# A change to a kernel

A Trainium2 kernel in Tile. Each change is traced through the code before it is run; then its result is given, and at the end why.

## The inputs

From the reference program:

~~~python
kernel_name = 'mk_seq_preln_d1_jaxref_r4_3aadac'
_drawn_inputs = setup_inputs
def setup_inputs(seed: int=0):
    np.random.seed(seed)
    _w = jnp.asarray
    def _L0_attn_setup():
        import jax, jax.numpy as jnp
        import numpy as np
        B, S, D = (4, 256, 512)
        H, G = (16, 2)
        HD = D // H
        def rotate_half(x):
            x1, x2 = (x[..., :x.shape[-1] // 2], x[..., x.shape[-1] // 2:])
            return jnp.concatenate([-x2, x1], axis=-1)
        key = jax.random.key(seed)
        ks = jax.random.split(key, 9)
        scale = 0.02
        return {'x': jax.random.normal(ks[0], (B, S, D), jnp.float32), 'wq': jax.random.normal(ks[1], (D, D), jnp.float32) * scale, 'bq': jnp.zeros((D,), jnp.float32), 'wk': jax.random.normal(ks[2], (D, G * HD), jnp.float32) * scale, 'bk': jnp.zeros((G * HD,), jnp.float32), 'wv': jax.random.normal(ks[3], (D, G * HD), jnp.float32) * scale, 'bv': jnp.zeros((G * HD,), jnp.float32), 'wo': jax.random.normal(ks[4], (D, D), jnp.float32) * scale, 'bo': jnp.zeros((D,), jnp.float32)}
    _L0_attn_in = _L0_attn_setup()
    def _L0_ffn_setup():
        import jax, jax.numpy as jnp
        import numpy as np
        E4M3_MAX = 448.0
        def _quant_e4m3(t):
            amax = jnp.max(jnp.abs(t)).astype(jnp.float32)
            scale = jnp.maximum(amax / E4M3_MAX, 1e-12)
            fp8 = (t.astype(jnp.float32) / scale).astype(jnp.float8_e4m3fn)
            return (fp8, scale)
        def _scaled_mm(a_fp8, b_fp8, sa, sb):
            acc = jnp.matmul(a_fp8.astype(jnp.float32), b_fp8.astype(jnp.float32))
            return (acc * (sa * sb)).astype(jnp.bfloat16)
        key = jax.random.key(seed)
        k1, k2 = jax.random.split(key)
        x = jax.random.normal(k1, (4, 512, 512), dtype=jnp.bfloat16)
        weight = (jax.random.normal(k2, (512, 512), dtype=jnp.bfloat16) * 0.02).astype(jnp.bfloat16)
        return {'x': x, 'weight': weight}
    _L0_ffn_in = _L0_ffn_setup()
    _d = {'L0_attn_x': _L0_attn_in['x'], 'L0_attn_wq': _L0_attn_in['wq'], 'L0_attn_bq': _L0_attn_in['bq'], 'L0_attn_wk': _L0_attn_in['wk'], 'L0_attn_bk': _L0_attn_in['bk'], 'L0_attn_wv': _L0_attn_in['wv'], 'L0_attn_bv': _L0_attn_in['bv'], 'L0_attn_wo': _L0_attn_in['wo'], 'L0_attn_bo': _L0_attn_in['bo'], 'L0_ffn_weight': _L0_ffn_in['weight']}
    _x0 = _d['L0_attn_x']
    _d['L0_attn_x'] = jax.random.normal(jax.random.fold_in(jax.random.key(seed), 1), (2, 2048, 512), dtype=_x0.dtype)
    del _x0
    return _d
def setup_inputs(seed=0):
    import zlib
    import numpy as np
    out = dict(_drawn_inputs(seed))
    spreads = {'L0_attn_bq': (0.0, 0.8),
     'L0_attn_bk': (0.0, 0.8),
     'L0_attn_bv': (0.0, 0.1),
     'L0_attn_bo': (0.0, 0.1)}
    factors = {'L0_attn_wq': 8.0, 'L0_attn_wk': 8.0, 'L0_attn_wv': 8.0}
    for name, (base, spread) in spreads.items():
        noise = np.random.default_rng([zlib.crc32(name.encode()), seed]).standard_normal(out[name].shape)
        drawn = base * np.exp(spread * noise) if base else spread * noise
        out[name] = jnp.asarray(drawn.astype(out[name].dtype))
    for name, factor in factors.items():
        out[name] = (out[name] * factor).astype(out[name].dtype)
    return out
~~~

## The kernel

This version passes the check below. Lines that stand in the diff are not repeated here, as marked.

~~~python
from contextlib import ExitStack
import concourse.bass as bass
import concourse.tile as tile
from concourse import bass_isa, mybir
from concourse._compat import with_exitstack
from concourse.masks import make_identity
F32 = mybir.dt.float32
F32R = mybir.dt.float32r
BF16 = mybir.dt.bfloat16
U32 = mybir.dt.uint32
AF = mybir.ActivationFunctionType
ALU = mybir.AluOpType
AX = mybir.AxisListType
P = 128
HEADS = 16
GROUPS = 2
HD = 32
TB = 512
NT = TB // P
EPS = 1e-5
E4M3_MAX = 448.0
@with_exitstack
def preln_attn_fp8_ffn_kernel(
    ctx: ExitStack,
    tc: tile.TileContext,
    x: bass.AP,
    wq: bass.AP,
    bq: bass.AP,
    wk: bass.AP,
    bk: bass.AP,
    wv: bass.AP,
    bv: bass.AP,
    wo: bass.AP,
    bo: bass.AP,
    w_ffn: bass.AP,
    cos_t: bass.AP,
    sin_t: bass.AP,
    rot_t: bass.AP,
    out: bass.AP,
):
    nc = tc.nc
    B, S, D = x.shape
    NB = S // TB
    NTS = S // P
    NKB = S // TB
    DC = D // P
    NBLK = B * NB
    QUADS = HEADS // 4
    KD = GROUPS * HD
    SCALE = 1.0 / HD
# ... lines 51 to 66 stand in the diff
    dram = ctx.enter_context(tc.tile_pool(name="dram", bufs=1, space=bass.MemoryType.DRAM))
    ps_t = ctx.enter_context(tc.tile_pool(name="ps_t", bufs=1, space=bass.MemoryType.PSUM))
    ps_s = ctx.enter_context(tc.tile_pool(name="ps_s", bufs=2, space=bass.MemoryType.PSUM))
    ps_av = ctx.enter_context(tc.tile_pool(name="ps_av", bufs=1, space=bass.MemoryType.PSUM))
    ps_work = ctx.enter_context(tc.tile_pool(name="ps_work", bufs=1, space=bass.MemoryType.PSUM))
    def t2(name, dtype=F32):
        return w2.tile([P, TB], dtype, tag="w2", name=name)
    spread = [0]
    def bank(name, dtype=F32):
        shape = [P, TB * 4 // mybir.dt.size(dtype)] if dtype != F32 else [P, TB]
        if attending[0]:
            return ps_work.tile(shape, dtype, tag="work", name=name)
        if name[:2] in ("pk", "pq"):
            pool, tag = (ps_av, "av") if name[1] == "k" else (ps_work, "work")
            return pool.tile(shape, dtype, tag=tag, name=name)
        spread[0] += 1
        return ps_t.tile(shape, dtype, tag="EO"[spread[0] % 2], name=name)
    x_in = x.rearrange("b (n t p) d -> (b n) p t d", t=NT, p=P)
    y_out = out.rearrange("b (n t p) d -> (b n) p t d", t=NT, p=P)
    def load_x(n, name):
        t = xpool.tile([P, NT, D], F32, tag="x", name=f"x_{name}_{n}")
        nc.sync.dma_start(t, x_in[n])
        return t
    x_kv = {0: load_x(0, "kv")}
    wkv_sb = const.tile([P, DC, 2 * KD], F32, tag="wkv", name="wkv_sb")
    nc.scalar.dma_start(wkv_sb[:, :, :KD], wk.rearrange("(c p) n -> p c n", p=P))
    nc.scalar.dma_start(wkv_sb[:, :, KD:], wv.rearrange("(c p) n -> p c n", p=P))
    bkv_sb = const.tile([2 * KD, 1], F32, tag="bkv", name="bkv_sb")
    bq_sb = const.tile([P, DC], F32, tag="bq", name="bq_sb")
    with nc.allow_non_contiguous_dma(reason="biases onto partitions"):
        nc.scalar.dma_start(bkv_sb[:KD], bk.rearrange("(p o) -> p o", o=1))
        nc.scalar.dma_start(bkv_sb[KD:], bv.rearrange("(p o) -> p o", o=1))
    rot_sb = const.tile([P, P], F32, tag="rot", name="rot_sb")
    nc.scalar.dma_start(rot_sb, rot_t)
    attending = [False]
    def load_tables(n):
        blk = n % NB
        if attending[0]:
            csb = cs.tile([P, 2, TB], F32, tag="cs", name=f"cs_{n}")
        else:
            csb = papool.tile([P, 2, TB], F32, tag="pa", name=f"cs_{n}")
        nc.sync.dma_start(csb[:, 0, :], cos_t[:, blk * TB : (blk + 1) * TB])
        nc.sync.dma_start(csb[:, 1, :], sin_t[:, blk * TB : (blk + 1) * TB])
        return csb
    tables = {0: load_tables(0)}
    x_kv[1] = load_x(1, "kv")
    wq_sb = const.tile([P, DC, D], F32, tag="wq", name="wq_sb")
    nc.scalar.dma_start(wq_sb, wq.rearrange("(c p) n -> p c n", p=P))
    with nc.allow_non_contiguous_dma(reason="biases onto partitions"):
        nc.scalar.dma_start(bq_sb, bq.rearrange("(c p) -> p c", p=P))
    tables[1] = load_tables(1)
    x_kv[2] = load_x(2, "kv")
    wo_sb = const.tile([P, DC, D], F32, tag="wo", name="wo_sb")
    bo_sb = const.tile([P, D], F32, tag="bo", name="bo_sb")
    ident = const.tile([P, P], F32, tag="ident", name="ident")
    make_identity(nc, ident)
    ident_bf = const.tile([P, P], BF16, tag="ident_bf", name="ident_bf")
    nc.vector.tensor_copy(ident_bf, ident)
    neg_half = const.tile([P, NT], F32, tag="neg_half", name="neg_half")
    nc.gpsimd.memset(neg_half, -0.5)
    ones = const.tile([P, HD], F32, tag="ones", name="ones")
    nc.gpsimd.memset(ones, 1.0)
    sel = const.tile([P, 4, P], F32R, tag="sel", name="sel")
    nc.gpsimd.memset(sel.bitcast(F32), 0.0)
    for j in range(4):
        nc.gpsimd.memset(sel[j * HD : j * HD + 2, j, :].bitcast(F32), -1.0)
    mrow = const.tile([P, HB], F32R, tag="mrow", name="mrow")
    nc.gpsimd.memset(mrow.bitcast(F32), 0.0)
    def layernorm_stats(src, mean, rstd, name, tiles=range(NT)):
# ... lines 136 to 145 stand in the diff
        nc.vector.tensor_copy(mean[:, at], mv[:, at, 0])
        nc.gpsimd.tensor_tensor(rstd[:, at], var[:, at], neg_half[:, at], ALU.pow)
    def quantized_scale(amax, scale, inv, name):
        across = bank(f"across_{name}")
        nc.tensor.transpose(across[:1, :P], amax, ident)
        whole = small.tile([1, 1], F32, tag="whole", name=f"whole_{name}")
        nc.vector.tensor_reduce(whole, across[:1, :P], AX.X, ALU.max)
        down = bank(f"down_{name}")
        nc.tensor.matmul(down[:, :1], sel[:1, 0, :].bitcast(F32), whole, start=True, stop=True)
        nc.vector.tensor_scalar(scale, down[:, :1], -1.0 / E4M3_MAX, 1e-12, ALU.mult, ALU.max)
        nc.vector.reciprocal(inv, scale)
    def round_e4m3(dst, v, magic):
        nc.vector.tensor_scalar(
# ... lines 159 to 164 stand in the diff
        hi = t2(f"hi_{name}", F32R)
        lo = t2(f"lo_{name}", F32R)
        nc.scalar.copy(hi[:rows], src)
        nc.gpsimd.tensor_tensor(lo[:rows], src, hi[:rows].bitcast(F32), ALU.subtract)
        return hi, lo
    mean1 = const.tile([P, NBLK, NT], F32, tag="mean1", name="mean1")
    rstd1 = const.tile([P, NBLK, NT], F32, tag="rstd1", name="rstd1")
    def normalized(n, xt, xnT, name):
        def normalize(i):
            if attending[0]:
                xn = t2(f"xn_{name}_{i}")
            else:
                xn = ppool.tile([P, 2, TB], F32, tag="p", name=f"xn_{name}_{i}")[:, 0, :]
            nc.vector.tensor_scalar(
                xn,
                xt[:, i, :],
                mean1[:, n, i : i + 1],
                rstd1[:, n, i : i + 1],
                ALU.subtract,
# ... lines 184 to 209 stand in the diff
    def rope(dst, q, u, rows, csb):
        nc.gpsimd.tensor_tensor(q[:rows], q[:rows], csb[:rows, 0, :], ALU.mult)
        nc.gpsimd.tensor_tensor(dst, u[:rows], q[:rows], ALU.add)
    stacked = {
        what: keys.tile([P, GROUPS, S], F32R, tag=what, name=what) for what in ("kS", "dkS")
    }
    halves_far = {
        (what, b): dram.tile([KD, 2, S], F32, tag=f"{what}_far_{b}", name=f"{what}_far_{b}")
        for what in ("kS", "dkS")
        for b in range(B)
    }
    vX = {}
    kx = const.tile([KD, BACK + TB], F32, tag="kx", name="kx")
    def stack(dst, src):
        for r, part in enumerate(src):
            nc.sync.dma_start(dst(slice(r * HD, (r + 1) * HD)).bitcast(F32), part)
    def fetch_keys(what, b, g):
        far = halves_far[what, b]
        stack(
            lambda rows: stacked[what][rows, g, :],
            [far[g * HD : (g + 1) * HD, h, :] for h in (0, 0, 1, 1)],
        )
    xnT_far = {
        n: dram.tile([P, DC, TB], F32, tag=f"xnT_far_{n}", name=f"xnT_far_{n}")
        for n in range(1, NBLK)
    }
    def load_xnT(n):
        t = xpool.tile([P, DC, TB], F32, tag="x", name=f"xnT_q_{n}")
        nc.sync.dma_start(t, xnT_far[n])
        return t
# ... lines 240 to 246 stand in the diff
        if b not in vX:
            vX[b] = wide.tile([P, NTS, GROUPS, HD], F32, tag="vX", name=f"vX_{b}", bufs=2)
        pk = bank(f"pk_{n}")
        yield from product(pk, lambda c: wkv_sb[:, c, :], lambda c: xnT[:, c, :])
        if blk == 0:
            nc.gpsimd.memset(kx[:, :BACK], 0.0)
        else:
# ... lines 254 to 262 stand in the diff
        nc.scalar.copy(
            vX[b][:, blk * NT : (blk + 1) * NT, :, :].rearrange("p i g d -> p i (g d)"),
# ... lines 265 to 273 stand in the diff
                src = t2(f"dk_{n}")[:KD]
                nc.gpsimd.tensor_tensor(src, kx[:, BACK:], kx[:, :TB], ALU.subtract)
            far = halves_far[what, b]
            for h, part in enumerate(halves(src, KD, f"{what}_{n}")):
                nc.sync.dma_start(far[:, h, cols], part[:KD].bitcast(F32))
            if b == 0:
                far = far.rearrange("(g d) h t -> d h g t", g=GROUPS)
                stack(
# ... lines 282 to 288 stand in the diff
        for m in range(QUADS):
            pq = bank(f"pq_{n}_{m}")
            yield from product(
                pq, lambda c, m=m: wq_sb[:, c, m * P : (m + 1) * P], lambda c: xnT[:, c, :]
# ... lines 293 to 302 stand in the diff
    def stack_queries(k):
        n, quad = quads[k]
        hi, lo = halves(q_raw.pop((n, quad)), P, f"q_{n}_{quad}")
        qst[k] = wide.tile([P, 4, TB], F32R, tag="qst", name=f"qst_{k}", bufs=2)
        far = dram.tile([P, 2, TB], F32, tag=f"q_far_{k % 2}", name=f"q_far_{k}")
        for h, part in enumerate((hi, lo)):
            nc.sync.dma_start(far[:, h, :], part.bitcast(F32))
        far = far.rearrange("(j d) h t -> d h j t", j=4)
        stack(lambda rows: qst[k][rows, :, :], [far[:, h, :, :] for h in (0, 1, 0, 1)])
    def batch(k):
        return quads[k][0] // NB
    def group(k):
        return quads[k][1] // (QUADS // GROUPS)
    def scores_for_maxima():
        for u, (k, half) in enumerate(units):
            part = small.tile([P, HT, 4, NKB], F32, tag="part", name=f"part_{u}", bufs=3)
            order = [(i, kb) for i in range(HT) for kb in range(NKB)]
            for i, kb in order if u else sorted(order, key=lambda at: at[1]):
                for j in range(4):
                    s = ps_s.tile([P, TB], F32, tag="s", name=f"s_{u}_{i}_{kb}_{j}")
                    at = (half * HT + i) * P
                    nc.tensor.matmul(
                        s,
                        qst[k][:, j, at : at + P],
                        stacked["kS"][:, group(k), kb * TB : (kb + 1) * TB],
                        start=True,
                        stop=True,
                    )
                    nc.vector.tensor_reduce(part[:, i, j, kb : kb + 1], s, AX.X, ALU.max)
                    if j == 1:
                        yield u
                if (i, kb) == (HT - 1, NKB - 1):
                    mview = mrow.rearrange("p (i j r) -> p i j r", i=HT, j=4)
                    mx = small.tile([P, HT, 4], F32, tag="mx", name=f"mx_{u}")
                    nc.vector.tensor_reduce(mx, part, AX.X, ALU.max)
                    nc.scalar.copy(mview[:, :, :, 0], mx)
                    nc.gpsimd.tensor_tensor(
                        mview[:, :, :, 1], mx, mview[:, :, :, 0].bitcast(F32), ALU.subtract
                    )
                yield u
    maxima = {}
    def gather_maxima(u):
        tp = ps_s.tile([P, TB], F32, tag="s", name=f"mtp_{u}")
        for i in range(HT):
            nc.tensor.transpose(
                tp[:, i * P : (i + 1) * P], mrow[:, i * P : (i + 1) * P].bitcast(F32), ident
            )
        mT = wide.tile([P, HB], F32R, tag="mT", name=f"mT_{u}")
        nc.scalar.copy(mT, tp[:, :HB])
        maxima[u] = mT
    mean2 = const.tile([P, NBLK, NT], F32, tag="mean2", name="mean2")
    rstd2 = const.tile([P, NBLK, NT], F32, tag="rstd2", name="rstd2")
    amax2 = const.tile([P, NBLK * NT], F32, tag="amax2", name="amax2")
    y_far = [
        dram.tile([P, NT, D], F32, tag=f"y_far_{n}", name=f"y_far_{n}") for n in range(NBLK - 2)
    ]
    y_near = {}
    def add_bias(xt, i):
        nc.gpsimd.tensor_tensor(xt[:, i, :], xt[:, i, :], bo_sb, ALU.add)
    def add_output(n, xt, attn, i, dims=range(DC)):
        po = bank(f"po_{n}_{i}_{dims[0]}")
        yield from product(
            po,
            lambda c: attn[:, dims[c], i * P : (i + 1) * P],
# ... lines 367 to 380 stand in the diff
                xt[:, i, :],
                mean2[:, n, i : i + 1],
                rstd2[:, n, i : i + 1],
# ... lines 384 to 393 stand in the diff
            yield from add_output(n, xt, attn, i)
        if n < len(y_far):
# ... lines 396 to 402 stand in the diff
            fetch_y(2, wide, "q", bufs=2)
            fetch_y(3, wide, "attn", bufs=2)
    def finish_most(n, xt, attn):
        for i in range(NT):
            add_bias(xt, i)
            yield from add_output(n, xt, attn, i, range(DC - 1))
    def finish_rest(n, xt, attn, half):
# ... lines 410 to 416 stand in the diff
        nc.sync.dma_start(y_near[n], y_far[n])
    w_scale = const.tile([P, 1], F32, tag="w_scale", name="w_scale")
    wT = const.tile([P, DC, D], BF16, tag="wT", name="wT")
    def prepare_weight(w_all):
# ... lines 421 to 447 stand in the diff
    def wide_block(tag, name, bufs=1):
        return wide.tile([P, DC, TB], F32, tag=tag, name=name, bufs=bufs)
    def together(*runs):
        live = list(runs)
        while live:
            for steps, n in list(live):
                for _ in range(n):
                    if next(steps, "end") == "end":
                        live.remove((steps, n))
                        break
    def first(steps, n):
        for _ in range(n):
# ... lines 460 to 467 stand in the diff
        xnT = {
            0: wide_block("xnT", "xnT_kv_0"),
            1: wide_block("attn", "xnT_kv_1", 2),
            2: wide_block("attn", "xnT_kv_2", 2),
        }
# ... lines 473 to 510 stand in the diff
        n, quad = quads[k]
# ... lines 512 to 528 stand in the diff
            for m, what in ((4, "kS"), (5, "dkS")):
                y_near[m] = stacked[what][:, 0, :].bitcast(F32).rearrange(
                    "p (i d) -> p i d", i=NT
                )
                nc.sync.dma_start(y_near[m], y_far[m])
        if half == 0:
            if k + 1 < len(quads) and k + 1 not in qst:
                while quads[k + 1] not in q_raw:
                    work()
                stack_queries(k + 1)
            b = batch(k)
            if b + 1 < B and n == (b + 1) * NB - 1:
                if quad == 2:
                    fetch_keys("kS", b + 1, 0)
                    fetch_keys("dkS", b + 1, 0)
# ... lines 544 to 575 stand in the diff
                nc.tensor.matmul(
                    avs[j * HD : (j + 1) * HD, 0, :],
                    vX[batch(k)][:, kc, group(k), :],
                    p[:, j, :],
                    start=(kc == 0),
                    stop=(kc == NTS - 1),
# ... lines 582 to 595 stand in the diff
    def add_pair(u, kc, a, b):
# ... lines 597 to 613 stand in the diff
        for u, (k, half) in enumerate(units):
            n, quad = quads[k]
            if half == 0 and quad == 0:
                attn_of[n] = wide.tile(
                    [P, QUADS, TB], F32, tag="attn", name=f"attn_{n}", bufs=2
                )
            enqueue(u)
            banks = [
# ... lines 622 to 673 stand in the diff
    x_inv = small.tile([P, 1], F32, tag="x_inv", name="x_inv")
    quantized_scale(xmax, x_scale, x_inv, "x")
    times = const.tile([P, NBLK, NT], F32, tag="times", name="times")
    nc.vector.tensor_scalar(times, rstd2, x_inv, None, ALU.mult)
    plus = const.tile([P, NBLK, NT], F32, tag="plus", name="plus")
    nc.vector.scalar_tensor_tensor(plus, mean2, -1.0, times, ALU.mult, ALU.mult)
    y_scale = small.tile([P, 1], F32, tag="y_scale", name="y_scale")
    nc.vector.tensor_tensor(y_scale, x_scale, w_scale, ALU.mult)
    for n in range(NBLK):
        yt = y_near[n]
        for half in range(NT // 2):
            v = ppool.tile([P, 2, D], F32, tag="p", name=f"v8_{n}_{half}")
            magic = ppool.tile([P, 2, D], F32, tag="p", name=f"magic_{n}_{half}")
            xq = papool.tile([P, 2, D], BF16, tag="pa", name=f"xq_{n}_{half}")
            for h in range(2):
                i = 2 * half + h
                nc.scalar.activation(
                    v[:, h, :],
                    yt[:, i, :],
                    AF.Identity,
# ... lines 694 to 700 stand in the diff
                for c in range(DC):
                    nc.tensor.transpose(tp[:, c, :], xq[:, h, c * P : (c + 1) * P], ident_bf)
                xqT = w2.tile([P, DC, P], BF16, tag="w2", name=f"xqT_{n}_{i}")
                nc.scalar.copy(xqT, tp)
                py = ps_t.tile([P, D], F32, tag="EO"[i % 2], name=f"py_{n}_{i}")
                for c in range(DC):
                    nc.tensor.matmul(
                        py, xqT[:, c, :], wT[:, c, :], start=(c == 0), stop=(c == DC - 1)
                    )
                y = w2.tile([P, D], BF16, tag="w2", name=f"y_{n}_{i}")
                nc.scalar.activation(y, py, AF.Copy, scale=y_scale)
                nc.vector.tensor_tensor(v[:, h, :], yt[:, i, :], y, ALU.add)
            some = slice(2 * half, 2 * half + 2)
            nc.sync.dma_start(y_out[n][:, some, :], v)
_INS = [
    "L0_attn_x",
    "L0_attn_wq",
    "L0_attn_bq",
    "L0_attn_wk",
    "L0_attn_bk",
    "L0_attn_wv",
    "L0_attn_bv",
    "L0_attn_wo",
    "L0_attn_bo",
    "L0_ffn_weight",
]
_OUTS = [((2, 2048, 512), "float32")]
def _tables(seq):
    import numpy as np
    exponent = np.arange(0, HD, 2, dtype=np.float32) / np.float32(HD)
    inv_freq = np.float32(1.0) / np.power(np.float64(2500), exponent).astype(np.float32)
    freqs = np.outer(inv_freq, np.arange(seq, dtype=np.float32)).astype(np.float32)
    freqs = np.tile(freqs, (P // (HD // 2), 1))
    rot = np.zeros((P, P), np.float32)
    for m in range(P):
        lower = m % HD < HD // 2
        rot[m + HD // 2 if lower else m - HD // 2, m] = -1.0 if lower else 1.0
    return {"cos": np.cos(freqs), "sin": np.sin(freqs), "rot": rot}
def kernel(**inputs):
    import numpy as _np
    import concourse.bacc as _bacc
    import concourse.tile as _tile
    from concourse import mybir as _mybir
    from concourse.bass_utils import run_bass_kernel_spmd as _run
    nc = _bacc.Bacc("TRN2", target_bir_lowering=False, num_devices=1)
    arrays, args = {}, []
    given = {name: inputs[name] for name in _INS}
    given.update(_tables(inputs["L0_attn_x"].shape[1]))
    for name, a in given.items():
        a = _np.ascontiguousarray(a)
        arrays[f"in_{name}_dram"] = a
        args.append(nc.dram_tensor(f"in_{name}_dram", a.shape, _mybir.dt.from_np(a.dtype), kind="ExternalInput").ap())
    for i, (shape, dtype) in enumerate(_OUTS):
        dt = _mybir.dt.from_np(_np.dtype(dtype))
        args.append(nc.dram_tensor(f"out_{i}_dram", shape, dt, kind="ExternalOutput").ap())
    with _tile.TileContext(nc) as tc:
        preln_attn_fp8_ffn_kernel(tc, *args)
    r = _run(nc, [arrays], core_ids=[0])
    return r.results[0]["out_0_dram"]
~~~

## The check

Each version is built for the chip and then run in the instruction-level simulator with its race detector on. The run must end, and the outputs must be finite and agree with the reference within bounds. A version can fail by a data race, a semaphore race, a deadlock, NaN or inf, wrong values, a read of memory that it has not written, or a refusal by the build. The simulator fills memory that was never written with NaN and refuses most reads of bytes that still belong to an earlier tile. Tile gives a tile its slot at its first write; tiles of one tag take their slots in the order in which the code first writes them, while other ready work may be reordered; a deadlock over slots is found when the kernel is built. The race detector takes semaphore waits and drains, with what follows from them, as order. Queue order serves between TensorE's matmuls and transposes, except in the row-tile case below; on another engine it does not order a compute instruction's write after an earlier compute instruction's read, whatever the distance. It also counts as data races, when nothing orders them, two engines on one PSUM bank and 32-partition quadrant, reads included; two matmuls from different row tiles of one tiling mode into one bank and quadrant; and two Pool instructions in which different Q7 cores both read or both write the same 16 partitions, the cores being counted from each operand's start partition. A wait on an engine's compute instruction covers its earlier compute instructions. Most reads of SBUF or PSUM bytes last written under another tensor's name are refused, padding included.

## Change 1, to the kernel above

~~~diff
--- before.py
+++ after.py
@@ -51,16 +51,17 @@
     HB = 256
     HT = HB // P
     HALVES = TB // HB
-    ROUND = 2
+    ROUND = 4
     ROUNDS = NTS // ROUND
     LEAD = 4
+    ON_PE, ON_DVE, OTHER = "PE", "DVE", "other"
     BACK = HB
     const = ctx.enter_context(tc.tile_pool(name="const", bufs=1))
     xpool = ctx.enter_context(tc.tile_pool(name="x", bufs=3))
     keys = ctx.enter_context(tc.tile_pool(name="keys", bufs=1))
     wide = ctx.enter_context(tc.tile_pool(name="wide", bufs=1))
-    ppool = ctx.enter_context(tc.tile_pool(name="p", bufs=6))
-    papool = ctx.enter_context(tc.tile_pool(name="pa", bufs=3))
+    ppool = ctx.enter_context(tc.tile_pool(name="p", bufs=5))
+    papool = ctx.enter_context(tc.tile_pool(name="pa", bufs=4))
     w2 = ctx.enter_context(tc.tile_pool(name="w2", bufs=6))
     cs = ctx.enter_context(tc.tile_pool(name="cs", bufs=1))
     small = ctx.enter_context(tc.tile_pool(name="small", bufs=4))
@@ -136,10 +137,9 @@
         stats = small.tile([P, NT, 6], F32, tag="stats", name=f"stats_{name}")
         mv = small.tile([P, NT, 2], F32, tag="mv", name=f"mv_{name}")
         for i in tiles:
+            yield ON_DVE
             nc.vector.bn_stats(stats[:, i, :], src[:, i, :])
             nc.vector.bn_aggr(mv[:, i, :], stats[:, i, :])
-            if i % 2:
-                yield
         at = slice(tiles[0], tiles[-1] + 1)
         var = small.tile([P, NT], F32, tag="var", name=f"var_{name}")
         nc.vector.tensor_scalar(var[:, at], mv[:, at, 1], EPS, None, ALU.add)
@@ -159,6 +159,7 @@
             magic.bitcast(U32), v.bitcast(U32), 0x7F800000, None, ALU.bitwise_and
         )
         nc.vector.tensor_scalar(magic, magic, 2.0**-6, 1.5 * 2.0**20, ALU.max, ALU.mult)
+        yield ON_DVE
         nc.vector.tensor_tensor(v, v, magic, ALU.add)
         nc.vector.tensor_tensor(dst, v, magic, ALU.subtract)
     def halves(src, rows, name):
@@ -184,26 +185,30 @@
                 ALU.mult,
             )
             return xn
-        xn = normalize(0)
-        yield
-        for i in range(NT):
-            ahead = normalize(i + 1) if i + 1 < NT else None
-            tp = bank(f"tp_{name}_{i}")
-            for c in range(DC):
-                nc.tensor.transpose(tp[:, c * P : (c + 1) * P], xn[:, c * P : (c + 1) * P], ident)
-            nc.scalar.copy(
-                xnT[:, :, i * P : (i + 1) * P], tp.rearrange("p (c t) -> p c t", c=DC)
-            )
-            xn = ahead
-            yield
+        for i in range(0, NT, 2):
+            xn = {}
+            for h in (i, i + 1):
+                yield ON_DVE
+                xn[h] = normalize(h)
+            for h in (i, i + 1):
+                yield ON_PE
+                tp = bank(f"tp_{name}_{h}")
+                for c in range(DC):
+                    nc.tensor.transpose(
+                        tp[:, c * P : (c + 1) * P], xn[h][:, c * P : (c + 1) * P], ident
+                    )
+                nc.scalar.copy(
+                    xnT[:, :, h * P : (h + 1) * P], tp.rearrange("p (c t) -> p c t", c=DC)
+                )
     def product(dst, lhs, rhs, chunks=DC):
         for c in range(chunks):
+            yield ON_PE
             nc.tensor.matmul(dst, lhs(c), rhs(c), start=(c == 0), stop=(c == chunks - 1))
-            if c < chunks - 1:
-                yield
     def rotated(q, csb, name):
+        yield ON_PE
         r = bank(f"r_{name}")
         nc.tensor.matmul(r, rot_sb, q, start=True, stop=True)
+        yield ON_DVE
         u = t2(f"u_{name}")
         nc.vector.tensor_tensor(u, r, csb[:, 1, :], ALU.mult)
         return u
@@ -240,7 +245,6 @@
     def project_kv(n, xt, xnT, csb):
         b, blk = divmod(n, NB)
         yield from layernorm_stats(xt, mean1[:, n, :], rstd1[:, n, :], f"1_{n}")
-        yield
         yield from normalized(n, xt, xnT, f"kv_{n}")
         if n > 0:
             nc.sync.dma_start(xnT_far[n], xnT)
@@ -254,9 +258,8 @@
             nc.gpsimd.tensor_copy(kx[:, :BACK], kx[:, TB:])
         kv = t2(f"kv_{n}")
         nc.scalar.activation(kv, pk, AF.Identity, bias=bkv_sb)
-        yield
-        u = rotated(kv, csb, f"k_{n}")
-        yield
+        u = yield from rotated(kv, csb, f"k_{n}")
+        yield ON_PE
         tv = bank(f"tv_{n}")
         for i in range(NT):
             nc.tensor.transpose(tv[:, i * P : (i + 1) * P], kv[:, i * P : (i + 1) * P], ident)
@@ -265,9 +268,9 @@
             tv.rearrange("p (i k) -> p i k", i=NT)[:, :, KD:],
         )
         rope(kx[:, BACK:], kv, u, KD, csb)
-        yield
         cols = slice(blk * TB, (blk + 1) * TB)
         for what in ("kS", "dkS"):
+            yield OTHER
             if what == "kS":
                 src = kx[:, BACK:]
             else:
@@ -282,7 +285,6 @@
                     lambda rows: stacked[what][rows, :, cols],
                     [far[:, h, :, cols] for h in (0, 0, 1, 1)],
                 )
-            yield
     q_raw = {}
     def project_q(n, xnT, csb):
         q = wide.tile([P, QUADS, TB], F32, tag="q", name=f"q_{n}", bufs=2)
@@ -293,10 +295,9 @@
             )
             raw = t2(f"q_{n}_{m}")
             nc.scalar.activation(raw, pq, AF.Identity, bias=bq_sb[:, m : m + 1])
-            yield
-            rope(q[:, m, :], raw, rotated(raw, csb, f"q_{n}_{m}"), P, csb)
+            u = yield from rotated(raw, csb, f"q_{n}_{m}")
+            rope(q[:, m, :], raw, u, P, csb)
             q_raw[n, m] = q[:, m, :]
-            yield
     quads = [(n, quad) for n in range(NBLK) for quad in range(QUADS)]
     units = [(k, half) for k in range(len(quads)) for half in range(HALVES)]
     qst = {}
@@ -367,14 +368,14 @@
             lambda c: wo_sb[:, dims[c], :],
             len(dims),
         )
+        yield ON_DVE
         nc.vector.tensor_tensor(xt[:, i, :], po, xt[:, i, :], ALU.add)
-        yield
     def second_norm(n, xt, tiles=range(NT)):
         yield from layernorm_stats(
             xt, mean2[:, n, :], rstd2[:, n, :], f"2_{n}_{tiles[0]}", tiles
         )
-        yield
         for i in tiles:
+            yield ON_DVE
             t = t2(f"xn2_{n}_{i}")
             nc.vector.tensor_scalar(
                 t,
@@ -384,10 +385,10 @@
                 ALU.subtract,
                 ALU.mult,
             )
+            yield ON_DVE
             nc.vector.tensor_reduce(
                 amax2[:, n * NT + i : n * NT + i + 1], t, AX.X, ALU.max, apply_absolute_value=True
             )
-            yield
     def finish_block(n, xt, attn):
         for i in range(NT):
             add_bias(xt, i)
@@ -396,7 +397,7 @@
             nc.sync.dma_start(y_far[n], xt)
         else:
             y_near[n] = xt
-        yield from second_norm(n, xt)
+        beside.append(Job(second_norm(n, xt)))
         if n == NBLK - 2:
             fetch_y(0, xpool, "x")
             fetch_y(1, wide, "xnT")
@@ -410,7 +411,7 @@
         tiles = range(half * HT, (half + 1) * HT)
         for i in tiles:
             yield from add_output(n, xt, attn, i, range(DC - 1, DC))
-        yield from second_norm(n, xt, tiles)
+        beside.append(Job(second_norm(n, xt, tiles)))
         y_near[n] = xt
     def fetch_y(n, pool, tag, **more):
         y_near[n] = pool.tile([P, NT, D], F32, tag=tag, name=f"y_{n}", **more)
@@ -421,27 +422,25 @@
         w = [w_all[:, o, :] for o in range(DC)]
         wmax = small.tile([P, DC], F32, tag="wmax", name="wmax")
         for o in range(DC):
+            yield ON_DVE
             nc.vector.tensor_reduce(
                 wmax[:, o : o + 1], w[o], AX.X, ALU.max, apply_absolute_value=True
             )
-            yield
         wmax1 = small.tile([P, 1], F32, tag="wmax1", name="wmax1")
         nc.vector.tensor_reduce(wmax1, wmax, AX.X, ALU.max)
         inv = const.tile([P, 1], F32, tag="winv", name="winv")
         quantized_scale(wmax1, w_scale, inv, "w")
-        yield
         for o in range(DC):
+            yield ON_DVE
             v = t2(f"w_scaled_{o}")
             nc.vector.tensor_scalar(v, w[o], inv, None, ALU.mult)
             magic = t2(f"w_magic_{o}")
-            round_e4m3(w[o], v, magic)
-            yield
-            yield
+            yield from round_e4m3(w[o], v, magic)
+            yield ON_PE
             tp = ps_work.tile([P, DC, P], BF16, tag="work", name=f"wtp_{o}")
             for c in range(DC):
                 nc.tensor.transpose(tp[:, c, :], w[o][:, c * P : (c + 1) * P], ident_bf)
             nc.scalar.copy(wT[:, :, o * P : (o + 1) * P], tp)
-            yield
     def run(steps):
         for _ in steps:
             pass
@@ -460,8 +459,9 @@
             if next(steps, "end") == "end":
                 return
             yield
-    FRONT = 2 + 1 + 1 + NT
+    FRONT = 1 + 3 * NT
     MIDDLE = DC + 1
+    QUERIES = DC + 2
     scores = scores_for_maxima()
     PART = HT * 2
     with tc.manual_schedule():
@@ -473,38 +473,51 @@
         kv = {n: project_kv(n, x_kv[n], xnT[n], tables[n]) for n in (0, 1)}
         q0 = project_q(0, xnT[0], tables[0])
         run(first(kv[0], FRONT))
-        together((kv[0], 1), (first(kv[1], FRONT), 1))
+        together((kv[0], 1), (first(kv[1], FRONT), 2))
         x_kv[3] = load_x(3, "kv")
         kv[2] = project_kv(2, x_kv[2], xnT[2], load_tables(2))
-        queries = first(q0, MIDDLE + 1)
-        together((kv[1], 1), (queries, 1), (first(kv[2], FRONT), 1))
+        queries = first(q0, 1 + QUERIES)
+        together((kv[1], 1), (queries, 1), (first(kv[2], FRONT), 2))
         assert (0, 0) in q_raw
         stack_queries(0)
         nc.sync.dma_start(wo_sb, wo.rearrange("(c p) n -> p c n", p=P))
         nc.sync.dma_start(bo_sb, bo.partition_broadcast(P))
-        queries = first(q0, MIDDLE + 1)
+        queries = first(q0, QUERIES)
         together((kv[2], 1), (queries, 1))
         kv[3] = project_kv(3, x_kv[3], wide_block("q", "xnT_kv_3", 2), load_tables(3))
-        together((first(kv[3], FRONT), 1), (first(scores, PART), 1))
+        together((first(kv[3], FRONT), 2), (first(scores, PART), 1))
         together((first(kv[3], MIDDLE), 1), (first(scores, PART), 1))
         together((kv[3], 1), (first(scores, PART), 1))
         run(first(scores, PART))
         gather_maxima(0)
     attending[0] = True
-    queue = [q0]
+    class Job:
+        def __init__(self, steps, kind=None):
+            self.steps = steps
+            self.kind = kind or next(steps)
+        def step(self):
+            self.kind = next(self.steps, None)
+    queue = [Job(q0, ON_PE)]
+    beside = []
+    finishing = []
     attn_of = {}
     def work():
-        while queue:
-            try:
-                next(queue[0])
-                return
-            except StopIteration:
-                queue.pop(0)
+        queue[0].step()
+        if queue[0].kind is None:
+            queue.pop(0)
+    def fill(kind, pieces=1):
+        for _ in range(pieces):
+            for jobs in (finishing, queue, beside):
+                if jobs and jobs[0].kind in (kind, OTHER):
+                    jobs[0].step()
+                    if jobs[0].kind is None:
+                        jobs.pop(0)
+                    break
     x_res = {}
     def later(project, n, x, *makes):
+        yield OTHER
         made = [make() for make in makes]
         csb = load_tables(n)
-        yield
         yield from project(n, x, *made, csb)
     def enqueue(u):
         k, half = units[u]
@@ -512,17 +525,16 @@
         if half == 0 and quad == 0:
             if NB + n < NBLK:
                 m = NB + n
-                queue.append(
-                    later(project_kv, m, load_x(m, "kv"), lambda m=m: wide_block("xnT", f"xnT_kv_{m}"))
-                )
+                make = lambda m=m: wide_block("xnT", f"xnT_kv_{m}")
+                queue.append(Job(later(project_kv, m, load_x(m, "kv"), make)))
             if n + 1 < NBLK:
-                queue.append(later(project_q, n + 1, load_xnT(n + 1)))
+                queue.append(Job(later(project_q, n + 1, load_xnT(n + 1))))
             if n > 0:
                 x_res[n - 1] = load_x(n - 1, "res")
             if n == NB:
                 w_all = xpool.tile([P, DC, D], BF16, tag="x", name="w_ffn")
                 nc.sync.dma_start(w_all, w_ffn.rearrange("(c p) k -> p c k", p=P))
-                queue.append(prepare_weight(w_all))
+                queue.append(Job(prepare_weight(w_all)))
             if n == NBLK - 1:
                 x_res[n] = load_x(n, "res")
         if n == NBLK - 1 and quad == 3 and half == 0:
@@ -544,32 +556,26 @@
             if b > 0 and n == b * NB and quad == 0:
                 fetch_keys("kS", b, 1)
                 fetch_keys("dkS", b, 1)
-    finishing = []
     def finish_heads(u, avs):
         k, half = units[u]
         n, quad = quads[k]
         both = w2.tile([P, 2, HB], F32, tag="w2", name=f"both_{u}")
         nc.scalar.copy(both, avs)
-        yield
         for c in range(HB // P):
+            yield ON_DVE
             piece = both[:, 1, c * P : (c + 1) * P]
             nc.vector.reciprocal(piece, piece)
-            yield
         nc.gpsimd.tensor_tensor(
             attn_of[n][:, quad, half * HB : (half + 1) * HB], both[:, 0, :], both[:, 1, :], ALU.mult
         )
         if n == NBLK - 1:
             if quad == QUADS - 2 and half == HALVES - 1:
-                queue.append(finish_most(n, x_res[n], attn_of[n]))
+                queue.append(Job(finish_most(n, x_res[n], attn_of[n])))
             elif quad == QUADS - 1:
-                queue.append(finish_rest(n, x_res[n], attn_of[n], half))
+                queue.append(Job(finish_rest(n, x_res[n], attn_of[n], half)))
         elif quad == QUADS - 1 and half == HALVES - 1:
-            queue.append(finish_block(n, x_res.pop(n), attn_of.pop(n)))
-    def step_finishing():
-        for f in list(finishing):
-            if next(f, "end") == "end":
-                finishing.remove(f)
-    def columns(u, chunks, probs, pairs, avs):
+            queue.append(Job(finish_block(n, x_res.pop(n), attn_of.pop(n))))
+    def columns(u, chunks, probs, sums, avs):
         k, half = units[u]
         for kc, p in zip(chunks, probs):
             for j in range(4):
@@ -582,14 +588,14 @@
                     tile_position=(0, j * HD),
                     skip_group_check=True,
                 )
-        for i, pa in enumerate(pairs):
+        for i, pa in enumerate(sums):
             for j in range(4):
                 nc.tensor.matmul(
                     avs[j * HD : (j + 1) * HD, 1, :],
                     ones,
                     pa[:, j, :],
                     start=False,
-                    stop=(chunks[-1] == NTS - 1 and i == len(pairs) - 1),
+                    stop=(chunks[-1] == NTS - 1 and i == len(sums) - 1),
                     tile_position=(0, j * HD),
                     skip_group_check=True,
                 )
@@ -597,17 +603,30 @@
         pa = papool.tile([P, 4, HB], F32, tag="pa", name=f"pa_{u}_{kc}")
         nc.gpsimd.tensor_tensor(pa, a, b, ALU.add)
         return pa
-    def close_round(before):
-        u, r, chunks, probs, pairs = before
-        if r == 0:
-            avs_of[u] = ps_av.tile([P, 2, HB], F32, tag="av", name=f"avs_{u}")
-        columns(u, chunks, probs, pairs, avs_of[u])
-        if r == ROUNDS - 1:
-            f = finish_heads(u, avs_of.pop(u))
-            next(f)
-            finishing.append(f)
-    avs_of = {}
-    before = None
+    def probabilities(u, T, kc):
+        k, half = units[u]
+        if kc < 2:
+            for j in range(4):
+                nc.tensor.matmul(
+                    T[:, j, :],
+                    sel[:, j, :],
+                    maxima[u],
+                    start=(j % 2 == 0),
+                    stop=True,
+                    skip_group_check=True,
+                )
+        for j in range(0, 4, 2):
+            nc.tensor.matmul(
+                T[:, j : j + 2, :],
+                stacked["dkS"][:, group(k), kc * P : (kc + 1) * P],
+                qst[k][:, j : j + 2, half * HB : (half + 1) * HB],
+                start=False,
+                stop=True,
+                skip_group_check=True,
+            )
+        p = ppool.tile([P, 4, HB], F32, tag="p", name=f"p_{u}_{kc}")
+        nc.scalar.activation(p, T, AF.Exp, scale=SCALE)
+        return p
     with tc.manual_schedule():
         for _ in range(LEAD):
             next(scores)
@@ -622,52 +641,40 @@
                 ps_t.tile([P, 4, HB], F32, tag="EO"[parity], name=f"T_{u}_{parity}")
                 for parity in range(2)
             ]
+            far_sum = None
             for r in range(ROUNDS):
                 chunks = list(range(r * ROUND, (r + 1) * ROUND))
-                probs = []
+                last = r == ROUNDS - 1
                 next(scores, None)
-                for slot, kc in enumerate(chunks):
-                    T = banks[kc % 2]
-                    if kc < 2:
-                        for j in range(4):
-                            nc.tensor.matmul(
-                                T[:, j, :],
-                                sel[:, j, :],
-                                maxima[u],
-                                start=(j % 2 == 0),
-                                stop=True,
-                                skip_group_check=True,
-                            )
-                    for j in range(0, 4, 2):
-                        nc.tensor.matmul(
-                            T[:, j : j + 2, :],
-                            stacked["dkS"][:, group(k), kc * P : (kc + 1) * P],
-                            qst[k][:, j : j + 2, half * HB : (half + 1) * HB],
-                            start=False,
-                            stop=True,
-                            skip_group_check=True,
-                        )
-                    p = ppool.tile([P, 4, HB], F32, tag="p", name=f"p_{u}_{kc}")
-                    nc.scalar.activation(p, T, AF.Exp, scale=SCALE)
-                    probs.append(p)
-                    if slot == 0:
-                        step_finishing()
-                        work()
-                pairs = [add_pair(u, r, *probs)]
-                if r == ROUNDS - 1 and u + 1 < len(units):
+                probs = [probabilities(u, banks[kc % 2], kc) for kc in chunks[:2]]
+                pair = add_pair(u, chunks[0], *probs)
+                next(scores, None)
+                if last and u + 1 < len(units):
                     gather_maxima(u + 1)
+                if r > 0:
+                    fill(ON_PE)
+                probs.append(probabilities(u, banks[0], chunks[2]))
                 next(scores, None)
-                if (n < NB and r % 4 == 1) or u >= len(units) - 2:
-                    work()
-                if before is not None:
-                    close_round(before)
-                before = (u, r, chunks, probs, pairs)
-        close_round(before)
+                probs.append(probabilities(u, banks[1], chunks[3]))
+                if last:
+                    sums = [far_sum, pair, *probs[2:]]
+                else:
+                    sums = [far_sum] if r > 0 else []
+                    far_sum = add_pair(u, chunks[2], *probs[2:])
+                    nc.gpsimd.dma_start(out=far_sum, in_=pair, accum_op=ALU.add)
+                fill(ON_PE)
+                next(scores, None)
+                fill(ON_DVE, 2)
+                if r == 0:
+                    avs = ps_av.tile([P, 2, HB], F32, tag="av", name=f"avs_{u}")
+                columns(u, chunks, probs, sums, avs)
+            finishing.append(Job(finish_heads(u, avs)))
         attending[0] = False
-        while finishing:
-            step_finishing()
-        while queue:
-            work()
+        for jobs in (finishing, queue, beside):
+            while jobs:
+                jobs[0].step()
+                if jobs[0].kind is None:
+                    jobs.pop(0)
     xmax = small.tile([P, 1], F32, tag="xmax", name="xmax")
     nc.vector.tensor_reduce(xmax, amax2, AX.X, ALU.max)
     x_scale = small.tile([P, 1], F32, tag="x_scale", name="x_scale")
@@ -694,7 +701,7 @@
                     bias=plus[:, n, i : i + 1],
                     scale=times[:, n, i : i + 1],
                 )
-            round_e4m3(xq, v, magic)
+            run(round_e4m3(xq, v, magic))
             for h in range(2):
                 i = 2 * half + h
                 tp = ps_s.tile([P, DC, P], BF16, tag="s", name=f"xtp_{n}_{i}")
~~~

### Trace

1. Hunks in order.
 - Constants: ROUND 2→4 (ROUNDS = 16/4 = 4). Pool `p` 6→5, pool `pa` 3→4, 4 KiB slots in both, so the total is unchanged.
 - `layernorm_stats`, `round_e4m3`, `normalized`, `product`, `rotated`: yields now carry a kind. `rotated` yields between the matmul into `r` and its read.
 - `project_kv`, `project_q`, `add_output`, `second_norm`: yields moved. `finish_block` and `finish_rest` put `second_norm` on `beside`.
 - `prepare_weight`: kinds.
 - Front phase: FRONT = 13, QUERIES = 6, new step ratios.
 - `Job`, `fill`, `work`: `fill` runs a queue step only when the kind matches or is `OTHER`.
 - `enqueue`: wraps jobs. `finish_heads`: a Job in `finishing`.
 - `columns`: `sums`. `probabilities` is split out; the main loop has an accumulating DMA into `far_sum`.
 - Tail drains the three lists; `run(round_e4m3(...))`.

2. Do the sums cover all 16 key chunks? Round 0: `sums` is empty, `far_sum` covers chunks 0-3. Round 1 uses it and makes 4-7. Round 2 uses that and makes 8-11. The last round uses `[far_sum, pair, *probs[2:]]`, that is 8-11, 12+13, 14, 15. Every chunk enters once. `start=(kc == 0)` comes first in the bank for each quadrant, so the first `start=False` one into the other half of each finds clear bits and overwrites. Closed.

3. Is `nc.gpsimd.dma_start(out=far_sum, in_=pair, accum_op=ALU.add)` legal and ordered? The Trainium skill allows an accumulate during DMA only on the GpSimd queue, which is the one used; both sides are fp32 SBUF. It also warns that another access to the destination bytes needs the completion semaphore. `far_sum` is written by `add_pair` before and read by `columns` one round later; both are tile accesses, which the framework orders with semaphores. Closed.

4. Slots of `pa` and `p`. Live at once in `pa`: `pair`, old `far_sum`, new `far_sum`, plus `tables[0]` until q0 ends: 4 of 4. The next `pair` reuses the slot of a pair whose DMA is already issued. In `p`, four `probs` are live and the fifth slot serves the next round; `columns` releases the rest earlier in the code. Closed.

5. `scores`: 4 per round, 4 rounds, 16 per unit, the unit's own 16 yields. `gather_maxima(u + 1)` comes after LEAD 4 + 12 + 2 = 18 calls, past the 16th, and before unit u+2 rewrites `mrow`. Closed.

6. Front phase: can `r` hold an E/O bank that another stream wants? Calls of `project_kv`: 13 front, mm0-mm3 in 14-17, `r` in 18, `u` in 19, `tv` in 20. In the second `together`, turn t runs kv1 call 13+t, q0 call t, kv2 calls 2t-1 and 2t. Turn 5: `r_k`, then tp1. Turn 6: `u_k`, `r_q`, tp2. Turn 7: `tv_1`, then `u_q`. The `spread` count goes r_q = s, tp2 = s+1, tv_1 = s+2, so `tv_1` has the tag of `r_q` and its first write precedes the read of `r_q` in the code. `u_q` is on VectorE, needs only `r_q` and a `w2` slot, and depends on nothing that waits for `tv_1`. There is no data cycle if VectorE work may go ahead; it is a possible build deadlock only if the whole code order is fixed. Left open, as unlikely.

7. Pace of the queue. Who guarantees `project_kv` for block 7 is done before its keys are fetched? `fetch_keys("kS", b + 1, 0)` runs in `enqueue` at `n == (b + 1) * NB - 1`, `quad == 2`, half 0: n = 3, k = 14, u = 28. It reads `far[g * HD : (g + 1) * HD, h, :]`, all 2048 columns of `halves_far["kS", 1]`. Columns 1536-2047 are written only by `nc.sync.dma_start(far[:, h, cols], ...)` in `project_kv(7)`, queued at u = 24. The only forcing loop, `while quads[k + 1] not in q_raw: work()`, asks at u = 28 for (3, 3), which belongs to `project_q(3)`.

8. Tokens per unit: round 0 gives one PE fill, and its two DVE fills go to `finishing` (`finish_heads` has two steps). Rounds 1-3 each give PE, PE, DVE, DVE. The queue advances only if its head kind matches. Step strings: kv = O, 6 D, PP, DD, PP, 4 P, P, D, P, O, O; q = O, then 4 × (5 P, D); finish = 4 × (4 P, D).

9. n = 0 has no finish job and the queue is empty by u = 7. At u = 8 the queue is kv5, q2, then finish 0 appended in round 0.
 - kv5: O in u8 r0; D pairs in u8 r1-r3; tp0 in u9 r0; tp1 and DD in r1; tp2, tp3 in r2; mm0, mm1 in r3; mm2 in u10 r0; mm3, `r`, `u` in r1; `tv`, kS, dkS in r2, then q2's O.
 - q2: two P in u10 r3, then one group closing per unit at r1 of u11, u12, u13, u14.
 - finish 0: from u14 r2; closes groups at u14 r3, u15 r2, u16 r1, u16 r3.

10. n = 2: kv6's O takes the last DVE token of u16. Its D pairs run in u17 r1-r3, `dkS` in u19 r2, q3 ends at u23 r1. Finish 1, queued at u16 ahead of kv7, runs u23 r2 to u25 r3: groups close at u23 r3, u24 r2, u25 r1, u25 r3. kv7's O takes the last token of u25.

11. kv7: D pairs in u26 r1-r3; tp0 in u27 r0; tp1 and DD in r1; tp2, tp3 in r2; mm0, mm1 in r3. At the start of u28 it still owes mm2, mm3, `r`, `u`, `tv`, kS and dkS: seven steps, and its key writes have not been emitted. `fetch_keys("kS", 1, 0)` and `fetch_keys("dkS", 1, 0)` are emitted there, ahead of them.

12. Does dependency tracking save this? It orders accesses as the code makes them: the fetch becomes an earlier read, the later write waits for it. No earlier tile stands at those bytes, each entry of `halves_far` being its own DRAM tile, so columns 1536-2047 were never written and hold NaN. They are part of what is fetched for `stacked["kS"]` and `stacked["dkS"]`, group 0 of batch 1.

13. Remaining places. `both` is drained in round 0 of the next unit, and `avs` with one slot is free once it is copied into `both`, at its own unit's end. `w2` peaks: `dkS` 3 tiles plus `both` and `t`, 5 of 6. `ps_work` is used by the queue head alone; `beside` needs no bank. `Job.__init__` finds a first yield in every job. All close.

14. Ranking. The fetch of batch 1 keys ahead of block 7's projection follows from fixed token counts and holds on every schedule: a read of DRAM bytes not yet written, which hold NaN. The bank order of step 6 is only a possible deadlock. The forecast is a read of never-written memory.

Verdict before the run: it reads memory that it has not written, or goes out of bounds (chance of passing: 8 in 100).

### Result

The version deadlocked.

~~~text
DeadlockException: Deadlock detected!
Tile x_res_1_5806 (needed by I-5807, InstDMACopy from kernel.py::89) is waiting for a slot of tag 'x' of pool 'x' (bufs=3); all of that tag's slots are held by x_kv_6_5802, x_res_0_3264, xnT_q_3_5804.
Tile p_16_9_5979 (needed by I-5980, InstActivation from kernel.py::628) is waiting for a slot of tag 'p' of pool 'p' (bufs=5); all of that tag's slots are held by p_16_4_5906, p_16_5_5910, p_16_6_5923, p_16_7_5933, p_16_8_5975.
If the tiles on a line above must be live at the same time, raise bufs= for their tag or give some of them another tag.
  line 763, in kernel: with _tile.TileContext(nc) as tc:
~~~

## Trying a fix

Tag `x` has three slots, held by x_kv_6, x_res_0 and xnT_q_3 when unit 16 emits the load of x_res_1. By step 9 finish 0 closes its last group only in u16 r3, so its y_far store and `second_norm`, both accessors of x_res_0, come later in the code; the store is on the same sync queue. The p line, p_16_4 to p_16_8 held, is likely a consequence. Replacing unconditional `work()` by `fill`, and moving `second_norm` to `beside`, removed the pace. A repair must finish old jobs before a block's loads. Doing so in `enqueue` also starts kv7 in u24, which mends the early key fetch of steps 7 to 12.

~~~diff
--- before.py
+++ after.py
@@ -524,4 +524,9 @@
         n, quad = quads[k]
         if half == 0 and quad == 0:
+            if n > 0:
+                while queue:
+                    work()
+                while beside:
+                    run(beside.pop(0).steps)
             if NB + n < NBLK:
                 m = NB + n
~~~

At u16 the rest of finish 0, its store and its norm now precede the load of x_res_1, so x_res_0 can be released. At u24 the queue is empty, and kv7 follows kv5's pattern, ending in u26 r2, before the fetch at u28. The drained jobs need one `ps_work` bank in turn and few `w2` slots beside `both`. What remains is a fault hidden in later blocks or in the accumulating DMA, which the build has not yet reached in simulation. Chance of passing: 72 in 100.

The patched version passed the check.

The run confirms that the patched version builds and passes the check; it was not run on a chip. The patch cures the fault: finish 0's store and norm now come before the load that takes their tile's slot. It gives up the fill by kind for whatever is left at each block start. The try's "must" is too strict: emitting the load of `x_res[n - 1]` only after those readers would break the same wait. How the `p` line hangs on the load stays inferred; the patch changes neither pool `p` nor the accumulating DMA, and that wait no longer stops the build. The key fetch at u28 still rests on counted steps; a forcing loop there would secure it.

## Why change 1 failed

The rule, borne out by the message and the passing run: under `manual_schedule`, taken here to keep the code's order on each queue, a load must not wait for a slot whose release needs work behind that load. Here the `y_far` store of `x_res_0` is written after the load on the same sync queue. In the earlier kernel `work()` advanced whatever headed the queue, and `second_norm` ran inside `finish_block`; that pace put the old residual tile's readers ahead of the next block's loads.

On a chip. The build stops while the instructions are being ordered, so no program exists and nothing reaches a chip.

The trace in hindsight. Step 13 went wrong: "All close" was written without visiting `xpool`, although step 1's hunks moved the last reader of an `x` tile onto `beside`. Step 9 already held the needed number, finish 0's last group at u16 r3. Set beside `x_res[n - 1] = load_x(n - 1, "res")` and `bufs=3`, it shows a fourth `x` tile demanded too early.

Step 14 therefore ranked first a fault that comes later. The fetch ahead of block 7 in steps 7 to 12 follows from the same starved queue; it was not run, since the build stopped first.

To carry over. When a change slows or defers queued work, list for each small pool the tile whose slot the next load takes, and check that none of its accesses, stores included, is written behind that load on the same queue or waits for work that is.
